# A change to a kernel

A Trainium2 kernel in raw Bass. Each change is traced through the code before it is run; then its result is given, and at the end why.

## The inputs

From the reference program:

~~~python
kernel_name = 'mk_adj_resnorm_d1_adj_r2_423bc6'
~~~

The reference program's inputs, by name, type and shape:

~~~text
x: float32 [16, 512, 384]
adj: float32 [16, 512, 512]
L0_gnn_wq: float32 [384, 384]
L0_gnn_bq: float32 [384]
L0_gnn_wk: float32 [384, 384]
L0_gnn_bk: float32 [384]
L0_gnn_wv: float32 [384, 384]
L0_gnn_bv: float32 [384]
L0_gnn_wo: float32 [384, 384]
L0_gnn_bo: float32 [384]
L0_gnn_w1: float32 [384, 1536]
L0_gnn_b1: float32 [1536]
L0_gnn_w2: float32 [1536, 384]
L0_gnn_b2: float32 [384]
L0_gnn_alpha1: float32 [384]
L0_gnn_gamma1: float32 [384]
L0_gnn_alpha2: float32 [384]
L0_gnn_gamma2: float32 [384]
~~~

## The kernel

This version passes the check below. Parts that the changes do not touch are left out, as marked.

~~~python
from contextlib import ExitStack
import concourse.bass as bass
from concourse import mybir
FP32 = mybir.dt.float32
FP32R = mybir.dt.float32r
ALU = mybir.AluOpType
ACT = mybir.ActivationFunctionType
P = 128
B, N, D = 16, 512, 384
H = 8
DH = D // H
F = 1536
TT = N // P
KT = D // P
JT = F // P
LAST = B - 1
EPS_RMS = 1e-6
EPS_LN = 1e-5
BIG = 3.0e38
DMA = 16
# ... lines 21 to 33 left out
K_DMAS = [2 * len(heads_of_tile(t)) for t in range(KT)]
C_DMAS = [2 * len(pieces_of_head(h)) for h in range(H)]
# ... lines 36 to 55 stand in the diff
    eng.wait_ge(sem, value)
def wait_apart(eng, sem, value, passed):
    if isinstance(value, int):
        wait_past(eng, sem, value)
    else:
        eng.compute_val(value)
        eng.wait_ge(passed, 1)
        eng.wait_ge(sem, value)
def attention_phase(nc, x, xT, adj, wq, bqT, wk, bkT, wv, bv, wo, bo, alpha1, gamma1, x1_dram):
    ctx = ExitStack()
    with ctx:
        def sb(name, shape, dt=FP32):
            return ctx.enter_context(nc.sbuf_tensor(name, shape, dt))
        def pb(name, shape):
            return ctx.enter_context(nc.psum_tensor(name, shape, FP32))
        def sem(name):
            return ctx.enter_context(nc.semaphore(name))
# ... lines 73 to 80 left out
        stage_hi = {n: sb(f"stage_{n}_hi", [P, N], FP32R) for n in "qk"}
        stage_lo = {n: sb(f"stage_{n}_lo", [P, N], FP32R) for n in "qk"}
        q_hl = sb("q_hl", [2 * DH, H, N], FP32R)
# ... lines 84 to 92 stand in the diff
        ctx_a = sb("ctx_a", [P, 2, N])
        ctx_b = sb("ctx_b", [P, 2, N])
        ctx_hi = sb("ctx_hi", [P, KT, N], FP32R)
# ... lines 96 to 99 left out
        gamma_b = sb("gamma_b", [P, D])
        bq_c = sb("bq_c", [P, KT])
# ... lines 102 to 107 stand in the diff
        sum_sq = sb("sum_sq", [P, TT])
        mean_sq = sb("mean_sq", [P, TT])
        rstd = sb("rstd", [P, TT])
        minus_half = sb("minus_half", [P, TT])
        ps_s = [pb(f"ps_s{i}", [P, N]) for i in range(2)]
        ps_t = [pb(f"ps_t{i}", [P, 2, N]) for i in range(2)]
        ps_g = [pb(f"ps_g{i}", [P, N]) for i in range(2)]
        w_loaded = {n: sem(f"w{n}_loaded") for n in "qkvo"}
        consts_loaded = sem("consts_loaded")
# ... lines 117 to 122 stand in the diff
        wo_step = sem("wo_step")
# ... lines 124 to 130 stand in the diff
        q_stacked = [sem(f"q_stacked{t}") for t in range(KT)]
        k_stacked = [sem(f"k_stacked{t}") for t in range(KT)]
        v_ready = sem("v_ready")
        v_hi_done = sem("v_hi_done")
# ... lines 135 to 140 stand in the diff
        transposed = sem("transposed")
        pT_hi_done = sem("pT_hi_done")
        pT_lo_done = sem("pT_lo_done")
        pv_ready = sem("pv_ready")
        ctx_staged = sem("ctx_staged")
# ... lines 146 to 151 left out
        resid_ready = sem("resid_ready")
# ... lines 153 to 156 left out
        x1_ready = sem("x1_ready")
        x1_stored = sem("x1_stored")
# ... lines 159 to 164 stand in the diff
            return 2 * KT * b + 2 * t + "qk".index(kind) + 1
        block = ctx.enter_context(nc.Block())
        @block.sync
# ... lines 168 to 179 stand in the diff
                    for tile, src, dst, n in pieces_of_head(h):
# ... lines 181 to 184 left out
                        if kind == "q":
                            sp.dma_start(q_hl[dst:dst + n, h, :].bitcast(FP32), hi).then_inc(q_stacked[t], DMA)
                            sp.dma_start(q_hl[DH + dst:DH + dst + n, h, :].bitcast(FP32), lo).then_inc(q_stacked[t], DMA)
                            sp.dma_start(q_lh[dst:dst + n, h, :].bitcast(FP32), lo).then_inc(q_stacked[t], DMA)
                            sp.dma_start(q_lh[DH + dst:DH + dst + n, h, :].bitcast(FP32), hi).then_inc(q_stacked[t], DMA)
                        else:
                            sp.dma_start(k_hl[dst:dst + n, h, :].bitcast(FP32), hi).then_inc(k_stacked[t], DMA)
                            sp.dma_start(k_hl[DH + dst:DH + dst + n, h, :].bitcast(FP32), lo).then_inc(k_stacked[t], DMA)
            def move_context(b, h):
                wait_apart(sp, ctx_staged, H * b + h + 1, zeroed)
                for t, dst, src, n in pieces_of_head(h):
                    wait_past(sp, ctx_split, KT * b + t + 1 - (2 if t == 2 else 1 if t == 0 else KT))
                    sp.dma_start(ctx_a[dst:dst + n, t % 2, :], ctx_stage[src:src + n, h % 2, :])\
                      .then_inc(ctx_moved[h % 2], DMA)
                    sp.dma_start(ctx_b[dst:dst + n, t % 2, :], ctx_stage[LO + src:LO + src + n, h % 2, :])\
                      .then_inc(ctx_moved[h % 2], DMA)
            def store_x1(b):
                sp.wait_ge(x1_ready, TT * b + TT)
# ... lines 203 to 229 stand in the diff
                if n == "q":
                    load_xT(0)
            sp.wait_ge(zeroed, 1)
# ... lines 233 to 275 stand in the diff
                    g = [h for h in heads if h % 2 == par][-1]
# ... lines 277 to 281 left out
                wait_apart(pool, ctx_summed, KT * b + t + 1, consts_ready)
# ... lines 283 to 286 left out
            def add_bo(b, t):
                pool.wait_ge(rows_loaded, DMA * (b + 1))
                wait_past(pool, x1_stored, DMA * b)
                pool.tensor_tensor(x1[:, t, :], raw_rows[:, t, :], bo_b[:, :], ALU.add)\
                    .then_inc(xbo_ready, 1)
            def inverse_rms(b, pair):
                s = slice(2 * pair, 2 * pair + 2)
                wait_apart(pool, squared, TT * b + 2 * pair + 2, consts_ready)
                pool.tensor_scalar(mean_sq[:, s], sum_sq[:, s], 1.0 / D, EPS_RMS, ALU.mult, ALU.add)\
                    .then_inc(mean_ready, 1)
                pool.wait_ge(mean_ready, 2 * b + pair + 1)
                pool.tensor_tensor(rstd[:, s], mean_sq[:, s], minus_half[:, s], ALU.pow)\
                    .then_inc(rstd_ready, 1)
            def add_gamma(b, t):
# ... lines 301 to 342 stand in the diff
            pool.memset(ident[:, :], 0.0).then_inc(consts_ready, 1)
            pool.wait_ge(consts_ready, 3)
            pool.affine_select(out=ident[:, :], in_=ident[:, :], compare_op=ALU.not_equal, fill=1.0,
# ... lines 346 to 353 stand in the diff
            pool.tensor_tensor(w_lo["o"][:, :, :], x1[:, 0:KT, :], w_hi["o"][:, :, :].bitcast(FP32),
# ... lines 355 to 362 stand in the diff
            batch(LAST, last=True)
            split_context(LAST, 2)
            inverse_rms(LAST, 0)
# ... lines 366 to 369 left out
        def _(act):
            def project_hi(b, kind, t, bank):
                act.wait_ge(proj_ready, proj_no(b, kind, t))
# ... lines 373 to 380 left out
            def v_hi(b, kt):
                act.wait_ge(v_ready, TT * b + kt + 1)
                wait_past(act, pv_ready, H * b)
                nc.scalar.activation(v_s[:, kt, :, 0:DH],
                                     ps_g[shared_bank(f"v{kt}")][:, 0:D].rearrange("p (h d) -> p h d", h=H),
# ... lines 386 to 394 stand in the diff
                act.wait_ge(transposed, pair_no(b, h, pair))
                wait_past(act, pv_ready, H * b + h)
                nc.scalar.activation(pT_hi[:, 2 * pair:2 * pair + 2, :, :],
                                     ps_t[pair][:, :, :].rearrange("p q (k i) -> p q k i", k=TT), ACT.Copy)\
                  .then_inc(pT_hi_done, 1)
            def stage_context(b, h):
                act.wait_ge(pv_ready, H * b + h + 1)
                wait_past(act, ctx_moved[h % 2], DMA * (C_DMAS_BATCH[h % 2] * b + context_dmas_before(h)))
                bank = shared_bank(f"pv{h}")
                nc.scalar.activation(ctx_stage[0:V_COLS, h % 2, :], ps_g[bank][0:V_COLS, :], ACT.Identity,
                                     bias=bv_c[0:V_COLS, h:h + 1]).then_inc(ctx_staged, 1)
            def square(b, t):
                act.wait_ge(resid_ready, TT * b + t + 1)
                wait_past(act, squared, TT * b + t)
# ... lines 409 to 445 stand in the diff
        def _(dve):
            def project_lo(b, kind, t, bank):
                dve.wait_ge(proj_hi, proj_no(b, kind, t))
                bias = bq_c if kind == "q" else bk_c
                nc.vector.scalar_tensor_tensor(out=stage_lo[kind][:, :], in0=ps_g[bank][:, :],
                                               scalar=bias[:, t:t + 1], in1=stage_hi[kind][:, :].bitcast(FP32),
                                               op0=ALU.add, op1=ALU.subtract).then_inc(proj_lo, 1)
            def v_lo(b, kt):
                dve.wait_ge(v_hi_done, TT * b + kt + 1)
# ... lines 455 to 474 stand in the diff
                nc.vector.tensor_tensor(pT_lo[:, s, :, :].rearrange("p q k i -> p (q k i)"),
                                        ps_t[pair][:, :, :].rearrange("p q n -> p (q n)"),
                                        pT_hi[:, s, :, :].rearrange("p q k i -> p (q k i)").bitcast(FP32),
                                        ALU.subtract).then_inc(pT_lo_done, 1)
            def residual(b, t):
                dve.wait_ge(wo_ready, TT * b + t + 1)
                dve.wait_ge(xbo_ready, TT * b + t + 1)
                nc.vector.tensor_tensor(x1[:, t, :], ps_g[shared_bank(f"wo{t}")][:, 0:D], x1[:, t, :], ALU.add)\
                    .then_inc(resid_ready, 1)
            def scale_rows(b, t):
                dve.wait_ge(rstd_ready, 2 * b + t // 2 + 1)
                nc.vector.scalar_tensor_tensor(out=x1[:, t, :], in0=x1[:, t, :], scalar=rstd[:, t:t + 1],
# ... lines 487 to 524 stand in the diff
                nc.vector.tensor_copy(hi, w_raw).then_inc(w_step, 1)
                steps += 1
                dve.wait_ge(w_step, steps)
# ... lines 528 to 543 stand in the diff
            batch(LAST, last=True)
            for t in range(TT):
                residual(LAST, t)
            for t in range(TT):
                scale_rows(LAST, t)
# ... lines 549 to 565 stand in the diff
                    for lhsT, rhs in ((a_hi, b_hi), (a_hi, b_lo), (a_lo, b_hi)):
# ... lines 567 to 570 left out
            def project(b, kind, t, bank):
                cols = slice(t * P, (t + 1) * P)
                three_passes(ps_g[bank][:, :],
# ... lines 574 to 580 stand in the diff
                               (w_hi["v"][:, k, :], w_lo["v"][:, k, :])) for k in range(KT)], v_ready)
            def scores(b, h, qt):
                if qt == 0:
# ... lines 584 to 609 stand in the diff
                out = ps_g[shared_bank(f"pv{h}")][0:V_COLS, :]
                for kt in range(TT):
                    v_head = v_s[:, kt, h, :]
# ... lines 613 to 616 left out
            def project_out(b, t):
                toks = slice(t * P, (t + 1) * P)
                three_passes(ps_g[shared_bank(f"wo{t}")][:, 0:D],
# ... lines 620 to 666 stand in the diff
                pe.wait_ge(ctx_staged, H * B)
                for earlier in range(t):
                    if shared_bank(f"wo{earlier}") == bank:
                        pe.wait_ge(resid_ready, TT * LAST + earlier + 1)
                project_out(LAST, t)
def feed_forward_phase(nc, x, w1, b1T, w2, b2, alpha2, gamma2, x1_dram, out):
    ctx = ExitStack()
    with ctx:
        def sb(name, shape, dt=FP32):
            return ctx.enter_context(nc.sbuf_tensor(name, shape, dt))
        def pb(name, shape):
            return ctx.enter_context(nc.psum_tensor(name, shape, FP32))
        def sem(name):
            return ctx.enter_context(nc.semaphore(name))
# ... lines 681 to 714 left out
        consts_loaded = sem("consts2_loaded")
        consts_ready = sem("consts2_ready")
        x1_loaded = sem("x1_loaded")
        rows_loaded = sem("rows2_loaded")
        w_step = sem("w12_step")
        w1_ready = sem("w1_ready")
        w2_ready = sem("w2_ready")
# ... lines 722 to 731 left out
        resid_ready = sem("resid2_ready")
# ... lines 733 to 745 left out
        def _(sp):
            def rows(ap):
                return ap.rearrange("(t p) d -> p t d", p=P)
            def batch(b, first=False, last=False):
                wait_past(sp, out_stored, DMA * TT * b)
                sp.dma_start(z[:, :, :], rows(x[b])).then_inc(rows_loaded, DMA)
                if not last:
                    wait_apart(sp, x1_transposed, KT * (b + 1), rows_loaded)
                    wait_apart(sp, xb2_ready, TT * (b + 1), rows_loaded)
                    sp.dma_start(x1_rows[:, :, :], rows(x1_dram[b + 1])).then_inc(x1_loaded, DMA)
# ... lines 756 to 760 left out
            sp.dma_start(x1_rows[:, :, :], rows(x1_dram[0])).then_inc(x1_loaded, DMA)
            for k in range(KT):
                sp.dma_start(w1_raw[:, k, :], w1[k * P:(k + 1) * P, :]).then_inc(w1_loaded, DMA)
            sp.dma_start(b1_c[:, :], b1T).then_inc(consts_loaded, DMA)
            sp.dma_start(w2_raw[:, :, :], w2.rearrange("(j p) d -> p j d", p=P)).then_inc(w2_loaded, DMA)
            sp.dma_start(b2_b[:, :], b2.partition_broadcast(P)).then_inc(consts_loaded, DMA)
# ... lines 767 to 774 left out
        def _(pool):
            def inverse_rms(b, t):
                wait_apart(pool, squared, TT * b + t + 1, consts_ready)
                pool.tensor_scalar(mean_sq[:, t:t + 1], sum_sq[:, t:t + 1], 1.0 / D, EPS_RMS,
                                   ALU.mult, ALU.add).then_inc(mean_ready, 1)
                pool.wait_ge(mean_ready, TT * b + t + 1)
                pool.tensor_tensor(rms[:, t:t + 1], mean_sq[:, t:t + 1], minus_half[:, t:t + 1], ALU.pow)\
                    .then_inc(rms_ready, 1)
# ... lines 783 to 789 left out
            def batch(b, first=False, last=False):
# ... lines 791 to 821 left out
        def _(act):
# ... lines 823 to 826 left out
            def batch(b, last=False):
# ... lines 828 to 835 left out
                for t in range(TT):
                    act.wait_ge(resid_ready, TT * b + t + 1)
                    wait_past(act, squared, TT * b + t)
                    nc.scalar.activation(squares[:, :], y[:, t, :], ACT.Square,
                                         accum_out=sum_sq[:, t:t + 1]).then_inc(squared, 1)
            for k in range(KT):
                x1T_high(0, k)
            act.wait_ge(consts_loaded, 4 * DMA)
# ... lines 844 to 848 left out
        def _(dve):
# ... lines 850 to 853 left out
            def residual(b, t):
                dve.wait_ge(down_ready, TT * b + t + 1)
                dve.wait_ge(xb2_ready, TT * b + t + 1)
                nc.vector.tensor_tensor(y[:, t, :], ps_y[t % 2][:, 0:D], y[:, t, :], ALU.add)\
                    .then_inc(resid_ready, 1)
            def second_sum(b, t):
                dve.wait_ge(rms_ready, TT * b + t + 1)
                nc.vector.scalar_tensor_tensor(out=y[:, t, :], in0=y[:, t, :], scalar=rms[:, t:t + 1],
                                               in1=alpha_b[:, :], op0=ALU.mult, op1=ALU.mult).then_inc(normed, 1)
                dve.wait_ge(xg_ready, TT * b + t + 1)
                dve.wait_ge(normed, TT * b + t + 1)
                nc.vector.tensor_tensor(z[:, t, :], y[:, t, :], z[:, t, :], ALU.add).then_inc(summed, 1)
                dve.wait_ge(summed, TT * b + t + 1)
                nc.vector.bn_stats(stats[:, t, :], z[:, t, :]).then_inc(stats_done, 1)
                wait_apart(dve, stats_done, TT * b + t + 1, consts_loaded)
                nc.vector.bn_aggr(mean_var[:, t, :], stats[:, t, :]).then_inc(aggregated, 1)
            def finish(b, t):
                dve.wait_ge(inv_std_ready, TT * b + t + 1)
                nc.vector.tensor_scalar(z[:, t, :], z[:, t, :], mean_var[:, t, 0:1], inv_std[:, t:t + 1],
                                        ALU.subtract, ALU.mult).then_inc(out_ready, 1)
            def batch(b, first=False, last=False):
# ... lines 875 to 896 left out
            for k in range(KT):
                dve.wait_ge(w1_loaded, KT * DMA)
                nc.vector.tensor_copy(w1_hi[:, k, :], w1_raw[:, k, :]).then_inc(w_step, 1)
                dve.wait_ge(w_step, k + 1)
                nc.vector.tensor_tensor(w1_lo[:, k, :], w1_raw[:, k, :], w1_hi[:, k, :].bitcast(FP32),
                                        ALU.subtract).then_inc(w1_ready, 1)
            dve.wait_ge(consts_loaded, 4 * DMA)
# ... lines 904 to 913 left out
        def _(pe):
# ... lines 915 to 922 left out
            def transpose_x1(b, k):
                wait_past(pe, x1T_lo_done, KT * b + k + 1 - KT)
                for t in range(TT):
# ... lines 926 to 932 stand in the diff
                    cols = slice(j * P, (j + 1) * P)
# ... lines 934 to 936 left out
                if not last:
# ... lines 938 to 943 stand in the diff
                    n = 0
# ... lines 945 to 953 left out
            pe.wait_ge(consts_ready, 3)
            pe.wait_ge(x1_loaded, DMA)
# ... lines 956 to 963 stand in the diff
def transformer_layer(nc, x, xT, adj, wq, bqT, wk, bkT, wv, bv, wo, bo, w1, b1T, w2, b2,
                      alpha1, gamma1, alpha2, gamma2, out):
    x1_dram = nc.dram_tensor("x1_rows_dram", (B, N, D), FP32, kind="Internal").ap()
# ... lines 967 to 992 left out
~~~

## The check

Each version is built for the chip and then run in the instruction-level simulator with its race detector on. The run must end, and the outputs must be finite and agree with the reference within bounds. A version can fail by a data race, a semaphore race, a deadlock, NaN or inf, wrong values, a read of memory that it has not written, or a refusal by the build. The simulator fills memory that was never written with NaN and refuses most reads of bytes that still belong to an earlier tile.

## Change 1, to the kernel above

~~~diff
--- before.py
+++ after.py
@@ -36,20 +36,37 @@
 C_DMAS_BATCH = [sum(C_DMAS[h] for h in range(par, H, 2)) for par in range(2)]
 def context_dmas_before(h):
     return sum(C_DMAS[g] for g in range(h % 2, h, 2))
-SHARED_USES = (["v0", "v1", "v2", "v3", "pv0", "wo0", "wo1", "pv1", "wo2", "wo3", "pv2",
-                "q0", "pv3", "k0", "pv4", "q1", "pv5", "k1", "pv6", "q2", "k2", "pv7"])
-PROLOGUE_USES = ["q0", "k0", "q1", "k1", "q2", "k2"]
-PROJ_SLOT = {3: [("q", 0)], 4: [("k", 0)], 5: [("q", 1)], 6: [("k", 1)], 7: [("q", 2), ("k", 2)]}
-WO_SLOT = {1: (0, 1), 2: (2, 3)}
+PAIRS = 2 * H
+AHEAD = 3
+SIDE = {0: ["v0", "v1"], 1: ["v2", "v3"], 2: ["q2"], 3: ["k2"], 4: ["wo0"], 5: ["wo1"], 6: ["wo2"],
+        7: ["wo3"], 8: ["q0"], 9: ["k0"], 11: ["q1"], 13: ["k1"]}
+PROLOGUE_USES = ["q0", "k0", "q1", "k1"]
+SHARED_USES = [s for p in range(PAIRS) for s in ([f"pv{(p // 2 - 1) % H}"] if p % 2 == 0 else []) + SIDE.get(p, [])]
+assert len(SHARED_USES) % 2 == 0 and len(PROLOGUE_USES) % 2 == 0
+def left_out(step, b):
+    if not isinstance(b, int):
+        return False
+    return (b == 0 and (step == "pv7" or step.startswith("wo"))
+            or b == LAST and step in PROLOGUE_USES)
+def batch_of(step, b):
+    if step == "pv7" or step.startswith("wo"):
+        return b - 1
+    return b + 1 if step in PROLOGUE_USES else b
 def shared_bank(step, prologue=False):
     return (PROLOGUE_USES if prologue else SHARED_USES).index(step) % 2
 def use_before(step, b):
-    omitted = ("wo",) if isinstance(b, int) and b == 0 else ("q", "k") if isinstance(b, int) and b == LAST else ()
     at = SHARED_USES.index(step)
     for s in SHARED_USES[at % 2:at:2][::-1]:
-        if not s.startswith(omitted or ("none",)):
-            return s, False
-    return (PROLOGUE_USES if isinstance(b, int) and b == 0 else SHARED_USES)[at % 2::2][-1], True
+        if not left_out(s, b):
+            return s, batch_of(s, b)
+    if isinstance(b, int) and b == 0:
+        return PROLOGUE_USES[at % 2::2][-1], 0
+    s = SHARED_USES[at % 2::2][-1]
+    return s, batch_of(s, b - 1)
+def steps_of(p, b, kinds):
+    return [(s, s[:-1], int(s[-1])) for s in SIDE.get(p, []) if s[:-1] in kinds and not left_out(s, b)]
+def pair_at(b, p):
+    return (b, p // 2, p % 2) if p < PAIRS else (b + 1, (p - PAIRS) // 2, p % 2)
 def wait_past(eng, sem, value):
     if isinstance(value, int) and value <= 0:
         return
@@ -84,9 +101,9 @@
         q_lh = sb("q_lh", [2 * DH, H, N], FP32R)
         k_hl = sb("k_hl", [2 * DH, H, N], FP32R)
         v_s = sb("v_s", [P, TT, H, V_COLS], FP32R)
-        adj_raw = sb("adj_raw", [P, 2, N])
-        adj_neg = sb("adj_neg", [P, TT, N])
-        probs = sb("probs", [P, 2, TT, N])
+        adj_s = sb("adj_s", [P, TT, N])
+        adj_first = sb("adj_first", [P, 2, N])
+        probs = sb("probs", [P, 8, N])
         pT_hi = sb("pT_hi", [P, TT, TT, P], FP32R)
         pT_lo = sb("pT_lo", [P, TT, TT, P], FP32R)
         ctx_stage = sb("ctx_stage", [P, 2, N])
@@ -102,6 +119,7 @@
         bk_c = sb("bk_c", [P, KT])
         bv_c = sb("bv_c", [P, H])
         ident = sb("ident", [P, P])
+        row_max = sb("row_max", [P, 2 * TT])
         neg_max = sb("neg_max", [P, 2 * TT])
         row_sum = sb("row_sum", [P, 2 * TT])
         inv_sum = sb("inv_sum", [P, 2 * TT])
@@ -117,6 +135,7 @@
         xT_loaded = sem("xT_loaded")
         rows_loaded = sem("rows_loaded")
         adj_loaded = [sem(f"adj_loaded{i}") for i in range(2)]
+        adj_first_loaded = sem("adj_first_loaded")
         zeroed = sem("zeroed")
         consts_ready = sem("consts_ready")
         w_step = sem("w_step")
@@ -124,7 +143,6 @@
         w_ready = {n: sem(f"w{n}_split") for n in "qkvo"}
         xT_hi_done = sem("xT_hi_done")
         xT_split = sem("xT_split")
-        adj_negated = sem("adj_negated")
         proj_ready = sem("proj_ready")
         proj_hi = sem("proj_hi")
         proj_lo = sem("proj_lo")
@@ -135,6 +153,7 @@
         v_lo_done = sem("v_lo_done")
         scores_ready = sem("scores_ready")
         logits_ready = sem("logits_ready")
+        neg_max_ready = sem("neg_max_ready")
         exp_done = sem("exp_done")
         inv_done = sem("inv_done")
         probs_ready = sem("probs_ready")
@@ -159,6 +178,8 @@
         bq_scaled = sem("bq_scaled")
         def score_no(b, h, qt):
             return H * TT * b + TT * h + qt + 1
+        def ring(h, qt):
+            return (TT * h + qt) % 8
         def pair_no(b, h, pair):
             return 2 * H * b + 2 * h + pair + 1
         def proj_no(b, kind, t):
@@ -168,12 +189,14 @@
         def _(sp):
             def load_xT(b):
                 sp.dma_start(raw_T, xT[b].rearrange("(k p) n -> p k n", p=P)).then_inc(xT_loaded, DMA)
-            def load_adj(b, qt):
-                wait_past(sp, adj_negated, TT * b + qt + 1 - 2)
-                sp.dma_start(adj_raw[:, qt % 2, :], adj[b, qt * P:(qt + 1) * P, :])\
-                  .then_inc(adj_loaded[qt % 2], DMA)
+            def load_adj(tile, b, pair, loaded):
+                rows = adj[b, 2 * pair * P:2 * (pair + 1) * P, :]
+                sp.dma_start(tile, rows.rearrange("(t p) k -> p t k", p=P)).then_inc(loaded, DMA)
+            def load_adj_pair(b, pair):
+                wait_apart(sp, logits_ready, score_no(b - 1, H - 1, 2 * pair + 1), zeroed)
+                load_adj(adj_s[:, 2 * pair:2 * pair + 2, :], b, pair, adj_loaded[pair])
             def stack_projection(b, kind, t, earlier):
-                if earlier is not None:
+                if not isinstance(earlier, int) or earlier >= 0:
                     wait_apart(sp, scores_ready, score_no(earlier, heads_of_tile(t)[-1], TT - 1), zeroed)
                 sp.wait_ge(proj_lo, proj_no(b, kind, t))
                 for h in heads_of_tile(t):
@@ -203,27 +226,27 @@
                 sp.dma_start(x1_dram[b].rearrange("(t p) d -> p t d", p=P), x1[:, :, :])\
                   .then_inc(x1_stored, DMA)
             def batch(b, first=False, last=False):
-                for h in range(H):
-                    if h == 0 and not last:
+                for p in range(PAIRS):
+                    if p == 0 and not last:
                         wait_past(sp, xbo_ready, TT * b)
                         load_xT(b + 1)
-                    if h == 1 and not last:
-                        load_adj(b + 1, 0)
-                        load_adj(b + 1, 1)
-                    if h == 3:
+                    if p == 1 and not last:
+                        wait_apart(sp, logits_ready, score_no(b, 0, 1), zeroed)
+                        load_adj(adj_first[:, :, :], b + 1, 0, adj_first_loaded)
+                    if p == 9:
                         sp.wait_ge(xT_split, KT * B if last else KT * (b + 2))
                         sp.dma_start(raw_rows, x[b].rearrange("(t p) d -> p t d", p=P))\
                           .then_inc(rows_loaded, DMA)
-                    if h == 4 and not first:
+                    if p == 12 and not first:
                         store_x1(b - 1)
-                    if h == 7 and not last:
-                        load_adj(b + 1, 2)
-                        load_adj(b + 1, 3)
-                    if not last:
-                        for kind, t in PROJ_SLOT.get(h, ()):
-                            stack_projection(b + 1, kind, t, b)
-                    move_context(b, h)
-            wide = probs[:, :, :, :].rearrange("p a t n -> p (a t n)")
+                    if p in (12, 13) and not last:
+                        load_adj_pair(b + 1, p - 12)
+                    for step, kind, t in steps_of(p, b, "qk"):
+                        of = batch_of(step, b)
+                        stack_projection(of, kind, t, of - 1)
+                    if p % 2 == 0 and not (first and p == 0):
+                        move_context(*((b, p // 2 - 1) if p else (b - 1, H - 1)))
+            wide = probs[:, :, :].rearrange("p a n -> p (a n)")
             for i, (n, w) in enumerate((("q", wq), ("k", wk), ("v", wv))):
                 sp.dma_start(wide[:, i * KT * D:(i + 1) * KT * D].rearrange("p (k n) -> p k n", k=KT),
                              w.rearrange("(k p) n -> p k n", p=P)).then_inc(w_loaded[n], DMA)
@@ -233,43 +256,31 @@
             sp.dma_start(bq_c[:, :], bqT).then_inc(consts_loaded, DMA)
             sp.dma_start(bk_c[:, :], bkT).then_inc(consts_loaded, DMA)
             sp.dma_start(bv_c[0:DH, :], bv).then_inc(consts_loaded, DMA)
-            load_adj(0, 0)
-            load_adj(0, 1)
+            load_adj(adj_first[:, :, :], 0, 0, adj_first_loaded)
+            load_adj(adj_s[:, 2:4, :], 0, 1, adj_loaded[1])
+            load_adj(adj_s[:, 0:2, :], 0, 0, adj_loaded[0])
             sp.dma_start(x1[:, 0:KT, :], wo.rearrange("(k p) n -> p k n", p=P)).then_inc(w_loaded["o"], DMA)
             sp.dma_start(bo_b[:, :], bo.partition_broadcast(P)).then_inc(consts_loaded, DMA)
             sp.dma_start(alpha_b[:, :], alpha1.partition_broadcast(P)).then_inc(consts_loaded, DMA)
             sp.dma_start(gamma_b[:, :], gamma1.partition_broadcast(P)).then_inc(consts_loaded, DMA)
-            load_adj(0, 2)
-            load_adj(0, 3)
-            for kind, t in (("q", 0), ("k", 0), ("q", 1), ("k", 1), ("q", 2), ("k", 2)):
-                stack_projection(0, kind, t, None)
+            for step in PROLOGUE_USES:
+                stack_projection(0, step[0], int(step[1]), -1)
             batch(0, first=True)
             with sp.Fori(1, LAST) as b:
                 batch(b)
             batch(LAST, last=True)
+            move_context(LAST, H - 1)
             store_x1(LAST)
             sp.wait_ge(x1_stored, DMA * B)
         @block.gpsimd
         def _(pool):
             def split_xT(b, k):
                 wait_apart(pool, xT_loaded, DMA * (b + 1), consts_ready)
-                wait_apart(pool, v_ready, TT * b, consts_ready)
+                wait_apart(pool, proj_ready, 2 * KT * b, consts_ready)
                 pool.tensor_copy(xT_hi[:, k, :], raw_T[:, k, :]).then_inc(xT_hi_done, 1)
                 pool.wait_ge(xT_hi_done, KT * b + k + 1)
                 pool.tensor_tensor(xT_lo[:, k, :], raw_T[:, k, :], xT_hi[:, k, :].bitcast(FP32),
                                    ALU.subtract).then_inc(xT_split, 1)
-            def negate_adj(b, qt):
-                pool.wait_ge(adj_loaded[qt % 2], DMA * (2 * b + qt // 2 + 1))
-                if not isinstance(b, int) or b > 0:
-                    wait_apart(pool, logits_ready, score_no(b - 1, H - 1, qt), consts_ready)
-                pool.tensor_scalar(adj_neg[:, qt, :], adj_raw[:, qt % 2, :], -1.0, None, ALU.mult)\
-                    .then_inc(adj_negated, 1)
-            def normalise(b, h, pair):
-                wait_apart(pool, inv_done, pair_no(b, h, pair), consts_ready)
-                for qt in (2 * pair, 2 * pair + 1):
-                    at = h % 2 * TT + qt
-                    pool.tensor_scalar(probs[:, h % 2, qt, :], probs[:, h % 2, qt, :],
-                                       inv_sum[:, at:at + 1], None, ALU.mult).then_inc(probs_ready, 1)
             def split_context(b, t):
                 heads = heads_of_tile(t)
                 for par in range(2):
@@ -301,42 +312,27 @@
                 pool.wait_ge(scaled, TT * b + t + 1)
                 pool.tensor_tensor(x1[:, t, :], x1[:, t, :], gamma_b[:, :], ALU.add).then_inc(x1_ready, 1)
             def batch(b, first=False, last=False):
-                for h in range(H):
-                    if h == 0 and not first:
+                for p in range(PAIRS):
+                    if p == 2 and not first:
                         split_context(b - 1, 2)
-                    if h == 1 and not last:
-                        split_xT(b + 1, 0)
-                        split_xT(b + 1, 1)
-                    if h == 2:
-                        if not first:
-                            inverse_rms(b - 1, 0)
-                        if not last:
-                            split_xT(b + 1, 2)
-                    if h == 3 and not first:
+                    if p in (4, 5, 6) and not last:
+                        split_xT(b + 1, p - 4)
+                    if p == 7 and not first:
+                        inverse_rms(b - 1, 0)
+                    if p == 8 and not first:
                         inverse_rms(b - 1, 1)
                         add_gamma(b - 1, 0)
                         add_gamma(b - 1, 1)
-                    if h == 4:
-                        if not first:
-                            add_gamma(b - 1, 2)
-                            add_gamma(b - 1, 3)
+                    if p == 9:
                         split_context(b, 0)
-                    if h == 5:
-                        add_bo(b, 0)
-                        add_bo(b, 1)
-                        add_bo(b, 2)
-                    if h == 6:
-                        add_bo(b, 3)
+                    if p == 11 and not first:
+                        add_gamma(b - 1, 2)
+                        add_gamma(b - 1, 3)
+                    if p in (12, 13):
+                        add_bo(b, 2 * (p - 12))
+                        add_bo(b, 2 * (p - 12) + 1)
+                    if p == 14:
                         split_context(b, 1)
-                    if h == 7 and not last:
-                        for qt in range(TT):
-                            negate_adj(b + 1, qt)
-                    if h + 1 < H:
-                        normalise(b, h + 1, 0)
-                        normalise(b, h + 1, 1)
-                    elif not last:
-                        normalise(b + 1, 0, 0)
-                        normalise(b + 1, 0, 1)
             pool.memset(bv_c[:, :], 0.0).then_inc(zeroed, 1)
             pool.memset(minus_half[:, :], -0.5).then_inc(consts_ready, 1)
             pool.memset(v_s[:, :, :, DH:LO].bitcast(FP32), 0.0).then_inc(consts_ready, 1)
@@ -346,8 +342,6 @@
                                base=0, pattern=[[-1, P]], channel_multiplier=1).then_inc(consts_ready, 1)
             for k in range(KT):
                 split_xT(0, k)
-            for qt in range(TT):
-                negate_adj(0, qt)
             pool.wait_ge(w_loaded["o"], DMA)
             pool.tensor_copy(w_hi["o"][:, :, :], x1[:, 0:KT, :]).then_inc(wo_step, 1)
             pool.wait_ge(wo_step, 1)
@@ -355,8 +349,6 @@
                                ALU.subtract).then_inc(w_ready["o"], 1)
             pool.wait_ge(w_ready["o"], 1)
             pool.wait_ge(consts_loaded, 6 * DMA)
-            normalise(0, 0, 0)
-            normalise(0, 0, 1)
             batch(0, first=True)
             with pool.Fori(1, LAST) as b:
                 batch(b)
@@ -386,9 +378,9 @@
                                      ACT.Copy)\
                   .then_inc(v_hi_done, 1)
             def exponent(b, h, qt):
-                at = h % 2 * TT + qt
-                act.wait_ge(logits_ready, score_no(b, h, qt))
-                nc.scalar.activation(probs[:, h % 2, qt, :], probs[:, h % 2, qt, :], ACT.Exp, scale=-1.0,
+                at = ring(h, qt)
+                act.wait_ge(neg_max_ready, pair_no(b, h, qt // 2))
+                nc.scalar.activation(probs[:, at, :], probs[:, at, :], ACT.Exp,
                                      bias=neg_max[:, at:at + 1], accum_out=row_sum[:, at:at + 1])\
                   .then_inc(exp_done, 1)
             def pT_high(b, h, pair):
@@ -409,37 +401,34 @@
                 nc.scalar.activation(squares[:, :], x1[:, t, :], ACT.Square,
                                      accum_out=sum_sq[:, t:t + 1]).then_inc(squared, 1)
             def batch(b, first=False, last=False):
-                for kt in range(TT):
-                    v_hi(b, kt)
-                for h in range(H):
-                    more = h + 1 < H or not last
-                    nb, nh = (b, h + 1) if h + 1 < H else (b + 1, 0)
-                    pT_high(b, h, 0)
-                    if more:
-                        exponent(nb, nh, 0)
-                        exponent(nb, nh, 1)
-                    pT_high(b, h, 1)
-                    if more:
-                        exponent(nb, nh, 2)
-                        exponent(nb, nh, 3)
-                    if not first:
-                        for t in WO_SLOT.get(h, ()):
+                for p in range(PAIRS):
+                    if not (last and p + AHEAD >= PAIRS):
+                        nb, nh, pair = pair_at(b, p + AHEAD)
+                        exponent(nb, nh, 2 * pair)
+                        exponent(nb, nh, 2 * pair + 1)
+                    if p % 2 == 0 and not (first and p == 0):
+                        stage_context(*((b, p // 2 - 1) if p else (b - 1, H - 1)))
+                    pT_high(b, p // 2, p % 2)
+                    for step, kind, t in steps_of(p, b, ("v", "q", "k", "wo")):
+                        if kind == "v":
+                            v_hi(b, t)
+                        elif kind == "wo":
                             square(b - 1, t)
-                    if not last:
-                        for kind, t in PROJ_SLOT.get(h, ()):
-                            project_hi(b + 1, kind, t, shared_bank(f"{kind}{t}"))
-                    stage_context(b, h)
+                        else:
+                            project_hi(batch_of(step, b), kind, t, shared_bank(step))
             act.wait_ge(consts_loaded, 6 * DMA)
             act.wait_ge(consts_ready, 4)
             act.wait_ge(bq_scaled, 1)
-            for kind, t in (("q", 0), ("k", 0), ("q", 1), ("k", 1), ("q", 2), ("k", 2)):
-                project_hi(0, kind, t, shared_bank(f"{kind}{t}", prologue=True))
-            for qt in range(TT):
-                exponent(0, 0, qt)
+            for step in PROLOGUE_USES:
+                project_hi(0, step[0], int(step[1]), shared_bank(step, prologue=True))
+            for p in range(AHEAD):
+                for qt in range(2 * (p % 2), 2 * (p % 2) + 2):
+                    exponent(0, p // 2, qt)
             batch(0, first=True)
             with act.Fori(1, LAST) as b:
                 batch(b)
             batch(LAST, last=True)
+            stage_context(LAST, H - 1)
             for t in range(TT):
                 square(LAST, t)
         @block.vector
@@ -455,20 +444,33 @@
                 nc.vector.tensor_tensor(v_s[:, kt, :, LO:V_COLS],
                                         ps_g[shared_bank(f"v{kt}")][:, 0:D].rearrange("p (h d) -> p h d", h=H),
                                         v_s[:, kt, :, 0:DH].bitcast(FP32), ALU.subtract).then_inc(v_lo_done, 1)
-            def logits(b, h, qt):
-                at = h % 2 * TT + qt
-                wait_apart(dve, scores_ready, score_no(b, h, qt), consts_loaded)
-                if h == 0:
-                    wait_apart(dve, adj_negated, TT * b + qt + 1, consts_loaded)
-                wait_apart(dve, transposed, pair_no(b, h, qt // 2) - 4, consts_loaded)
-                nc.vector.tensor_tensor_reduce(out=probs[:, h % 2, qt, :], in0=ps_s[qt % 2][:, :],
-                                               in1=adj_neg[:, qt, :], scale=1.0, scalar=BIG,
-                                               op0=ALU.add, op1=ALU.min,
-                                               accum_out=neg_max[:, at:at + 1]).then_inc(logits_ready, 1)
-            def invert_sums(b, h, pair):
-                at = h % 2 * TT + 2 * pair
+            def logits(b, h, pair):
+                for qt in (2 * pair, 2 * pair + 1):
+                    at = ring(h, qt)
+                    rows = adj_first[:, qt, :] if h == 0 and pair == 0 else adj_s[:, qt, :]
+                    wait_apart(dve, scores_ready, score_no(b, h, qt), consts_loaded)
+                    if h == 0 and pair == 0:
+                        wait_apart(dve, adj_first_loaded, DMA * (b + 1), consts_loaded)
+                    elif h == 0 or h == 1 and pair == 0:
+                        wait_apart(dve, adj_loaded[pair], DMA * (b + 1), consts_loaded)
+                    wait_apart(dve, transposed, pair_no(b, h, pair) - 4, consts_loaded)
+                    nc.vector.tensor_tensor_reduce(out=probs[:, at, :], in0=ps_s[qt % 2][:, :],
+                                                   in1=rows, scale=1.0, scalar=-BIG,
+                                                   op0=ALU.add, op1=ALU.max,
+                                                   accum_out=row_max[:, at:at + 1]).then_inc(logits_ready, 1)
+            def negate_max(b, h, pair):
+                at = ring(h, 2 * pair)
+                dve.wait_ge(logits_ready, score_no(b, h, 2 * pair + 1))
+                nc.vector.tensor_scalar(neg_max[:, at:at + 2], row_max[:, at:at + 2], -1.0, None, ALU.mult)\
+                    .then_inc(neg_max_ready, 1)
+            def normalise(b, h, pair):
+                at = ring(h, 2 * pair)
                 dve.wait_ge(exp_done, score_no(b, h, 2 * pair + 1))
                 nc.vector.reciprocal(inv_sum[:, at:at + 2], row_sum[:, at:at + 2]).then_inc(inv_done, 1)
+                dve.wait_ge(inv_done, pair_no(b, h, pair))
+                for i in (at, at + 1):
+                    nc.vector.tensor_scalar(probs[:, i, :], probs[:, i, :], inv_sum[:, i:i + 1], None,
+                                            ALU.mult).then_inc(probs_ready, 1)
             def pT_low(b, h, pair):
                 dve.wait_ge(pT_hi_done, pair_no(b, h, pair))
                 s = slice(2 * pair, 2 * pair + 2)
@@ -487,38 +489,31 @@
                                                in1=alpha_b[:, :], op0=ALU.mult, op1=ALU.mult)\
                     .then_inc(scaled, 1)
             def batch(b, first=False, last=False):
-                for kt in range(TT):
-                    v_lo(b, kt)
-                for h in range(H):
-                    more = h + 1 < H or not last
-                    nb, nh = (b, h + 1) if h + 1 < H else (b + 1, 0)
-                    pT_low(b, h, 0)
-                    if more:
-                        logits(nb, nh, 0)
-                        logits(nb, nh, 1)
-                    pT_low(b, h, 1)
-                    if more:
-                        invert_sums(nb, nh, 0)
-                        logits(nb, nh, 2)
-                        logits(nb, nh, 3)
-                    if not first:
-                        for t in WO_SLOT.get(h, ()):
+                for p in range(PAIRS):
+                    if not (last and p + AHEAD >= PAIRS):
+                        ahead = pair_at(b, p + AHEAD)
+                        logits(*ahead)
+                        negate_max(*ahead)
+                    if not (last and p + AHEAD - 1 >= PAIRS):
+                        normalise(*pair_at(b, p + AHEAD - 1))
+                    pT_low(b, p // 2, p % 2)
+                    for step, kind, t in steps_of(p, b, ("v", "q", "k", "wo")):
+                        if kind == "v":
+                            v_lo(b, t)
+                        elif kind == "wo":
                             residual(b - 1, t)
-                        if h in (2, 3):
-                            scale_rows(b - 1, 2 * (h - 2))
-                            scale_rows(b - 1, 2 * (h - 2) + 1)
-                    if not last:
-                        for kind, t in PROJ_SLOT.get(h, ()):
-                            project_lo(b + 1, kind, t, shared_bank(f"{kind}{t}"))
-                    if more:
-                        invert_sums(nb, nh, 1)
-            wide = probs[:, :, :, :].rearrange("p a t n -> p (a t n)")
+                        else:
+                            project_lo(batch_of(step, b), kind, t, shared_bank(step))
+                    if p in (8, 10) and not first:
+                        scale_rows(b - 1, p - 8)
+                        scale_rows(b - 1, p - 7)
+            wide = probs[:, :, :].rearrange("p a n -> p (a n)")
             steps = 0
             for i, n in enumerate("qkv"):
                 w_raw = wide[:, i * KT * D:(i + 1) * KT * D]
                 dve.wait_ge(w_loaded[n], DMA)
                 if n == "q":
-                    nc.vector.tensor_scalar(w_raw, w_raw, -DH ** -0.5, None, ALU.mult).then_inc(w_step, 1)
+                    nc.vector.tensor_scalar(w_raw, w_raw, DH ** -0.5, None, ALU.mult).then_inc(w_step, 1)
                     steps += 1
                     dve.wait_ge(w_step, steps)
                 hi, lo = (w[n][:, :, :].rearrange("p k n -> p (k n)") for w in (w_hi, w_lo))
@@ -528,16 +523,17 @@
                 nc.vector.tensor_tensor(lo, w_raw, hi.bitcast(FP32), ALU.subtract).then_inc(w_ready[n], 1)
                 if n == "q":
                     dve.wait_ge(consts_loaded, 6 * DMA)
-                    nc.vector.tensor_scalar(bq_c[:, :], bq_c[:, :], -DH ** -0.5, None, ALU.mult)\
+                    nc.vector.tensor_scalar(bq_c[:, :], bq_c[:, :], DH ** -0.5, None, ALU.mult)\
                         .then_inc(bq_scaled, 1)
             dve.wait_ge(bq_scaled, 1)
             dve.wait_ge(w_ready["v"], 1)
-            for kind, t in (("q", 0), ("k", 0), ("q", 1), ("k", 1), ("q", 2), ("k", 2)):
-                project_lo(0, kind, t, shared_bank(f"{kind}{t}", prologue=True))
-            for qt in range(TT):
-                logits(0, 0, qt)
-            invert_sums(0, 0, 0)
-            invert_sums(0, 0, 1)
+            for step in PROLOGUE_USES:
+                project_lo(0, step[0], int(step[1]), shared_bank(step, prologue=True))
+            for p in range(AHEAD):
+                logits(0, p // 2, p % 2)
+                negate_max(0, p // 2, p % 2)
+            for p in range(AHEAD - 1):
+                normalise(0, p // 2, p % 2)
             batch(0, first=True)
             with dve.Fori(1, LAST) as b:
                 batch(b)
@@ -549,17 +545,16 @@
         @block.tensor
         def _(pe):
             def wait_for_bank(step, b):
-                user, iteration_before = use_before(step, b)
-                it = b - 1 if iteration_before else b
-                no = int(user[-1])
-                if user.startswith("v"):
-                    pe.wait_ge(v_lo_done, TT * it + no + 1)
-                elif user.startswith("pv"):
-                    pe.wait_ge(ctx_staged, H * it + no + 1)
-                elif user.startswith("wo"):
-                    pe.wait_ge(resid_ready, TT * (it - 1) + no + 1)
+                user, of = use_before(step, b)
+                kind, no = user[:-1], int(user[-1])
+                if kind == "v":
+                    pe.wait_ge(v_lo_done, TT * of + no + 1)
+                elif kind == "pv":
+                    pe.wait_ge(ctx_staged, H * of + no + 1)
+                elif kind == "wo":
+                    pe.wait_ge(resid_ready, TT * of + no + 1)
                 else:
-                    pe.wait_ge(proj_lo, proj_no(it + 1, user[0], no))
+                    pe.wait_ge(proj_lo, proj_no(of, kind, no))
             def three_passes(out, pairs, done):
                 n = 0
                 for (a_hi, a_lo), (b_hi, b_lo) in pairs:
@@ -574,7 +569,6 @@
                              [((w_hi[kind][:, k, cols], w_lo[kind][:, k, cols]),
                                (xT_hi[:, k, :], xT_lo[:, k, :])) for k in range(KT)], proj_ready)
             def project_v(b, kt):
-                wait_for_bank(f"v{kt}", b)
                 toks = slice(kt * P, (kt + 1) * P)
                 three_passes(ps_g[shared_bank(f"v{kt}")][:, 0:D],
                              [((xT_hi[:, k, toks], xT_lo[:, k, toks]),
@@ -584,26 +578,22 @@
                     for t, *_ in pieces_of_head(h):
                         pe.wait_ge(q_stacked[t], DMA * Q_DMAS[t] * (b + 1))
                         pe.wait_ge(k_stacked[t], DMA * K_DMAS[t] * (b + 1))
-                if score_first(b, h, qt) is None:
-                    pe.wait_ge(logits_ready, score_no(b, h, qt) - 2)
+                wait_past(pe, logits_ready, score_no(b, h, qt) - 2)
                 toks = slice(qt * P, (qt + 1) * P)
                 nc.tensor.matmul(ps_s[qt % 2][:, :], lhsT=q_hl[:, h, toks], rhs=k_hl[:, h, :],
                                  start=True, stop=False)
                 nc.tensor.matmul(ps_s[qt % 2][:, :], lhsT=q_lh[:, h, toks], rhs=k_hl[:, h, :],
                                  start=False, stop=True).then_inc(scores_ready, 1)
-            def score_first(b, h, qt):
-                return True if isinstance(b, int) and b == 0 and h == 0 and qt < 2 else None
             def transpose_probs(b, h, pair):
                 pe.wait_ge(probs_ready, score_no(b, h, 2 * pair + 1))
                 wait_past(pe, pT_lo_done, pair_no(b, h, pair) - 2)
                 for j in range(2):
                     for kt in range(TT):
                         last = nc.tensor.transpose(ps_t[pair][:, j, kt * P:(kt + 1) * P],
-                                                   probs[:, h % 2, 2 * pair + j, kt * P:(kt + 1) * P],
+                                                   probs[:, ring(h, 2 * pair + j), kt * P:(kt + 1) * P],
                                                    ident[:, :])
                 last.then_inc(transposed, 1)
             def attend(b, h):
-                wait_for_bank(f"pv{h}", b)
                 if h == 0:
                     pe.wait_ge(v_lo_done, TT * b + TT)
                 pe.wait_ge(pT_lo_done, pair_no(b, h, 1))
@@ -620,47 +610,47 @@
                              [((ctx_hi[:, k, toks], ctx_lo[:, k, toks]),
                                (w_hi["o"][:, k, :], w_lo["o"][:, k, :])) for k in range(KT)], wo_ready)
             def batch(b, first=False, last=False):
-                for kt in range(TT):
-                    project_v(b, kt)
-                for h in range(H):
-                    more = h + 1 < H or not last
-                    nb, nh = (b, h + 1) if h + 1 < H else (b + 1, 0)
-                    transpose_probs(b, h, 0)
-                    if more:
-                        scores(nb, nh, 0)
-                        scores(nb, nh, 1)
-                    transpose_probs(b, h, 1)
-                    if more:
-                        scores(nb, nh, 2)
-                        scores(nb, nh, 3)
-                    if not first:
-                        for t in WO_SLOT.get(h, ()):
+                for p in range(PAIRS):
+                    if not (last and p + AHEAD >= PAIRS):
+                        nb, nh, pair = pair_at(b, p + AHEAD)
+                        scores(nb, nh, 2 * pair)
+                        scores(nb, nh, 2 * pair + 1)
+                    if p % 2 == 0 and not (first and p == 0):
+                        of, h = (b, p // 2 - 1) if p else (b - 1, H - 1)
+                        wait_for_bank(f"pv{h}", b)
+                        attend(of, h)
+                    transpose_probs(b, p // 2, p % 2)
+                    for step, kind, t in steps_of(p, b, ("v", "q", "k", "wo")):
+                        wait_for_bank(step, b)
+                        if kind == "v":
+                            project_v(b, t)
+                        elif kind == "wo":
                             if t == 0:
                                 pe.wait_ge(ctx_split, KT * b)
-                            wait_for_bank(f"wo{t}", b)
                             project_out(b - 1, t)
-                    if not last:
-                        for kind, t in PROJ_SLOT.get(h, ()):
-                            if t == 0:
-                                pe.wait_ge(xT_split, KT * (b + 2))
-                            wait_for_bank(f"{kind}{t}", b)
-                            project(b + 1, kind, t, shared_bank(f"{kind}{t}"))
-                    attend(b, h)
+                        else:
+                            of = batch_of(step, b)
+                            if t == 0 and kind == "q":
+                                pe.wait_ge(xT_split, KT * (of + 1))
+                            project(of, kind, t, shared_bank(step))
             pe.wait_ge(consts_ready, 4)
             pe.wait_ge(xT_split, KT)
-            for i, (kind, t) in enumerate((("q", 0), ("k", 0), ("q", 1), ("k", 1), ("q", 2), ("k", 2))):
-                pe.wait_ge(w_ready[kind], 1)
+            for i, step in enumerate(PROLOGUE_USES):
+                pe.wait_ge(w_ready[step[0]], 1)
                 if i >= 2:
                     pe.wait_ge(proj_lo, i - 1)
-                project(0, kind, t, shared_bank(f"{kind}{t}", prologue=True))
-            for qt in range(TT):
-                scores(0, 0, qt)
+                project(0, step[0], int(step[1]), shared_bank(step, prologue=True))
+            for p in range(AHEAD):
+                for qt in range(2 * (p % 2), 2 * (p % 2) + 2):
+                    scores(0, p // 2, qt)
             pe.wait_ge(w_ready["v"], 1)
             batch(0, first=True)
             pe.wait_ge(w_ready["o"], 1)
             with pe.Fori(1, LAST) as b:
                 batch(b)
             batch(LAST, last=True)
+            wait_for_bank("pv7", B)
+            attend(LAST, H - 1)
             pe.wait_ge(ctx_split, KT * B)
             for t in range(TT):
                 bank = shared_bank(f"wo{t}")
@@ -926,7 +916,7 @@
                     last = nc.tensor.transpose(ps_x[k][:, t * P:(t + 1) * P], x1_rows[:, t, k * P:(k + 1) * P],
                                                ident[:, :])
                 last.then_inc(x1_transposed, 1)
-            def batch(b, last=False):
+            def batch(b, first=False, last=False):
                 pe.wait_ge(x1T_lo_done, KT * (b + 1))
                 for j in range(JT):
                     wait_past(pe, hidden_ready, JT * b + j + 1 - BUFS)
@@ -938,6 +928,8 @@
                     pe.wait_ge(x1_loaded, DMA * (b + 2))
                     for k in range(KT):
                         transpose_x1(b + 1, k)
+                if first:
+                    pe.wait_ge(w2_ready, 2)
                 for t in range(TT):
                     wait_past(pe, resid_ready, TT * b + t + 1 - 2)
                     toks = slice(t * P, (t + 1) * P)
@@ -956,8 +948,7 @@
             for k in range(KT):
                 transpose_x1(0, k)
             pe.wait_ge(w1_ready, KT)
-            pe.wait_ge(w2_ready, 2)
-            batch(0)
+            batch(0, first=True)
             with pe.Fori(1, LAST) as b:
                 batch(b)
             batch(LAST, last=True)
~~~

### Trace

1. The diff in order.
- Constants and helpers: `SHARED_USES` rebuilt from `SIDE`, `PROLOGUE_USES` shortened to four entries, `use_before` rewritten; new `left_out`, `batch_of`, `steps_of`, `pair_at`. These choose the `ps_g` bank and the batch in each bank wait.
- SBUF: `adj_raw`, `adj_neg` become `adj_s` [P,4,512] and `adj_first` [P,2,512]; `probs` becomes [P,8,N]; `row_max` is new.
- Semaphores: `adj_first_loaded`, `neg_max_ready` added, `adj_negated` removed.
- SP: adjacency loads by pair, stacking, context moves one pair later.
- Pool: negation and normalise removed, `split_xT` gated by `proj_ready`, steps moved.
- ACT: exponent three pairs ahead, scale -1 removed.
- DVE: logits with max, `negate_max`, normalise; positive q scale.
- PE: `wait_for_bank`, `scores`, `attend` moved, a tail `wait_for_bank("pv7", B)`.
- Feed forward: `w2_ready` wait moved into the first batch.

2. Space. Removed are 4 KiB (`adj_raw`) and 8 KiB (`adj_neg`); added are 8 KiB and 4 KiB. `probs` stays at 16 KiB per partition. Growth is `row_max`, 32 bytes. The raw weights need 3*3*384 = 3456 floats of the 4096 in `probs`. PSUM stays at 2+4+2 = 8 banks. Nothing stands out.

3. Probs ring. `ring` gives pair n slots 2n%8 and the next. Does `logits` overwrite slots still being transposed? It waits `transposed` at `pair_no - 4`; for pair 4 that is 5-4 = 1, pair 0 transposed. PE emits that at p=0, DVE needs it at p=1. `row_sum` and `neg_max` of pair n-4 are finished because DVE waited `exp_done` in `normalise` of n-4. RAW on one engine is covered: `logits_ready` before `negate_max`, `inv_done` before the scaling. The Trainium skill names such waits as a cure, since the DRAIN emitted after every Vector op does not make a same-engine read-after-write safe. Closed.

4. Sign. Before, -q.k + (-adj) with min and exp of scale -1. Now `DH ** -0.5`, `adj_s`, `op1=ALU.max` with `scalar=-BIG`, then `-1.0` into `neg_max`. exp(logit - max) is the same value. `bq_c` changes sign too. Closed.

5. Adjacency. `adj_first` for b+1 is loaded at SP p=1 after `logits_ready >= score_no(b,0,1)`; those two logits are its only readers. `adj_s` pair 0 is reloaded after `score_no(b,7,1)` (DVE p=11), pair 1 after `score_no(b,7,3)` (DVE p=12). First reads of b+1: pair 16 at p=13 from `adj_first`, pair 17 at p=14 waiting `adj_loaded[1]`, pair 18 at p=15 waiting `adj_loaded[0]`. Each load follows the previous batch's waiter, so no early increment can meet a wait. Good.

6. Projections. Does `split_xT(b+1)` overwrite `xT_hi` while v, q2 or k2 of b use it? It waits `proj_ready >= 6*(b+1)`, which is k2 of b, at PE p=3, after v3 at p=1. The Trainium skill on TensorE says matmuls complete in program order, so v is covered. Stacking q2 waits scores of (b-1, 7, 3); q0 of b+1 waits (b,2,3), issued at p=2. Scores of b+1 head 0 run at p=13, after q0 and k0 at p=8 and 9. No cycle there.

7. Context. `attend(b,h)` sits at p=2h+2 and waits `pT_lo_done` from p=2h+1. `v_hi` waits `pv_ready >= 8b`, and PE issues head 7 of b-1 at p=0 ahead of v0. SP `move_context(b,5)` at p=12 waits `ctx_split >= 3b+1`, given by Pool at p=9. Pool p=8 waits DVE `scale_rows` at p=8, which waits Pool p=7. These advance.

8. Bank order. `SHARED_USES` has 22 entries: pv7, v0, v1, v2, v3, pv0, q2, k2, pv1, wo0, wo1, pv2, wo2, wo3, pv3, q0, k0, pv4, q1, pv5, k1, pv6. For b=0: v0 falls to prologue k1, `proj_lo >= 4`; v1 skips pv7 and falls to q1, 3. pv2 skips wo0 and waits k2 of 0. For a middle b: pv7 (index 0) falls to `SHARED_USES[0::2][-1]` = k1, batch `batch_of("k1", b-1)` = b, `proj_lo >= 6b+4`; produced at p=13 of b-1. v0 waits pv6 of b-1, `ctx_staged >= 8b-1`. For LAST: pv4 skips q0 and takes wo3. All are reachable.

9. The tail: `wait_for_bank("pv7", B)` with B=16. Does the lookup allow for the projections left out of the last batch? In `use_before("pv7", 16)`, `at` = 0, so the loop over `SHARED_USES[0:0:2]` is empty. 16 is not 0, so `s = SHARED_USES[at % 2::2][-1]` = "k1" and `return s, batch_of(s, b - 1)` gives `batch_of("k1", 15)` = 16. `left_out` is never consulted on this path. `wait_for_bank` emits `pe.wait_ge(proj_lo, proj_no(16, "k", 1))`. `proj_no` is `2 * KT * b + 2 * t + "qk".index(kind) + 1` = 96+2+1+1 = 100.

10. Who raises `proj_lo`, and how far? Prologue: 4. Batch 0: q2, k2, then q0, k0, q1, k1 of batch 1, total 10. The loop runs b=1..14, 6 each: 10+84 = 94. `batch(LAST)` has `left_out(step, 15)` true for the four names of `PROLOGUE_USES`, so DVE issues only q2 and k2: 96. No tail line calls `project_lo`. The count ends at 96 and PE waits for 100 for ever.

11. Consequence: `attend(LAST, 7)` never issues, `pv_ready` stays at 127, ACT stops in `stage_context(LAST, 7)`, and SP in `move_context(LAST, 7)`. The phase does not end.

12. Feed forward: `if first: pe.wait_ge(w2_ready, 2)` still precedes the down projection, so it is harmless.

13. Forecast: the early accesses are ordered by the printed waits, and the tail wait of 100 against at most 96 is certain on every schedule. A hang is expected at the last head of the last batch. Some stage-buffer waits in `project_hi` are left out, and no finding rests on them.

Verdict before the run: it deadlocks (chance of passing: 3 in 100).

### Result

The version deadlocked.

~~~text
DeadlockException: Deadlock detected!
simulate(): machine quiescent with 6 timeline(s) still parked — deadlock:
  The program has branches, so an instruction said to be still to come may never run.
  Core 0: PE is stuck at I-4262 (EventSemaphore, just before kernel.py:604): proj_lo (Sem122) is 96 and must be >= 100. Everything found on this core that adds to it has run; DVE I-2432 (TensorScalarPtr, kernel.py:439) is the last in program order.
  Core 0: ACT is stuck at I-1492 (EventSemaphore, just before kernel.py:396): pv_ready (Sem141) is 127 and must be >= 128. PE I-4270 (Matmult, kernel.py:604) would add 1, but comes 8 instructions after I-4262, where PE is stuck.
  Core 0: DVE is stuck at I-2600 (EventSemaphore, just before kernel.py:484): wo_ready (Sem148) is 60 and must be >= 61. PE I-4281 (Matmult, kernel.py:562) would add 1, but comes 18 instructions after I-4262, where PE is stuck; 3 more instructions would add to it.
  Core 0: PL is stuck at I-806 (TensorTensor, kernel.py:290): ctx_moved1 (Sem144) is 2528 and must be >= 2560. SP I-527 (DMACopy, kernel.py:220) would add 16, but comes 1 instruction after I-526, where SP is stuck; 1 more instruction would add to it.
  Core 0: SP is stuck at I-526 (EventSemaphore, just before kernel.py:220): ctx_staged (Sem142) is 127 and must be >= 128. ACT I-1493 (Activation, kernel.py:396) would add 1, but comes 1 instruction after I-1492, where ACT is stuck.
~~~

## Trying a fix

Steps 9 and 10 found it: PE stuck at I-4262, `proj_lo` 96 against 100, is the tail lookup naming "k1" of batch 16. A repair can filter that fallback through `left_out` for batch `b - 1`, yielding "pv3" of 15, `ctx_staged` 124.

~~~diff
--- before.py
+++ after.py
@@ -62,5 +62,5 @@
     if isinstance(b, int) and b == 0:
         return PROLOGUE_USES[at % 2::2][-1], 0
-    s = SHARED_USES[at % 2::2][-1]
+    s = [u for u in SHARED_USES[at % 2::2] if not left_out(u, b - 1)][-1]
     return s, batch_of(s, b - 1)
 def steps_of(p, b, kinds):
~~~

For `b` = 16 the filter drops k1, q1 and k0, so PE waits for `ctx_staged` 124. Its wait for head 6 already reached 126, so the tail wait holds at once, and the other parked engines follow. Loop lookups keep their answers, because `left_out` is False for a symbolic batch and drops nothing for 14. The remaining risk is the feed-forward phase, where the later `w2_ready` wait meets left-out lines; that risk looks small. Chance of passing: 88 in 100.

The patched version passed the check.

The run confirms that the phase now ends and that nothing behind the tail wait, the moved `w2_ready` wait included, fails this check; the patched version was not run on a chip. The patch cures the fault without adding order: PE has already waited for `ctx_staged` 126, so 124 holds at once. No overlap or part of the change is given up. The filter is not the only possible repair: a tail wait written directly for `ctx_staged` 124 would name the same step. The printed code shows no other place to mend.

## Why change 1 failed

The deciding rule comes from the code: a wait ends only if the steps that are issued raise its semaphore to the target. The kernel before the change also took an unfiltered last entry in `use_before`, but it called `attend(b, h)` inside each batch, so it looked up no batch past `LAST`.

A chip would hang too: the Trainium skill's page "Debugging Trainium Hangs" lists unsatisfiable semaphore waits as a cause.

The trace in hindsight. The forecast was right. Steps 9 and 10 decided it, and step 11 foresaw ACT and SP parked behind PE; the message adds DVE and Pool. Step 7 relied partly on context-split lines left out, and step 13 named left-out stage-buffer waits; the patched version shows no fault from either in this check.

To carry over. When software pipelining moves a step past the last batch, evaluate its wait helpers at that extra index and compare each target with the total of increments, leaving out of that total the steps that the last batch omits.
